# A change to a kernel

A Trainium2 kernel in raw Bass. Each change is traced through the code before it is run; then its result is given, and at the end why.

## The inputs

From the reference program:

~~~python
kernel_name = 'mk_conv_preact_d4_conv_nchw16_29c659'
~~~

The reference program's inputs, by name, type and shape:

~~~text
x: float32 [1, 16, 2048, 2048]
L0_conv_weights: float32 [15, 16, 16]
L0_conv_bias: float32 [15]
L1_conv_weights: float32 [15, 16, 16]
L1_conv_bias: float32 [15]
L2_conv_weights: float32 [15, 16, 16]
L2_conv_bias: float32 [15]
L3_conv_weights: float32 [15, 16, 16]
L3_conv_bias: float32 [15]
~~~

## The kernel

This version passes the check below. Parts that the changes do not touch are left out, as marked.

~~~python
import itertools
from contextlib import ExitStack
import numpy as np
import concourse.bass as bass
from concourse import mybir
LAYERS = 4
CH = 16
BLK = 128
PAIR = 2 * CH
SUB = 4
RANGE = 64
WROWS = 2
WIDE = PAIR * WROWS
COLS = BLK // WIDE
CHUNKS = RANGE // WROWS
REGIONS = CHUNKS // COLS
BANK_REGIONS = 4
MARKS = 2
DATA = PAIR * SUB
EIGHT = 2 * DATA + MARKS * COLS
VW = RANGE // SUB // 2 * EIGHT
QUAD = 4
HALF_AT = 16
BY_STRIP = 2
V_SLOTS = 2 * QUAD
ROWS = 6 * CH
FEATS = 5 * CH
EPS = 1e-5
U_, V_, E_, B_, P_, Q_ = (slice(CH * k, CH * k + CH) for k in range(6))
# ... lines 30 to 44 left out
        def left(xyz):
            x, y, z = xyz
            return (count[0] - x - y, count[1] - 3 + x, count[2] - z, count[3] - 6 + z + y)
# ... lines 48 to 65 left out
def pair_tiles(n):
    return [tile for group in quads(n)[0] for tile in group]
def quad_ranges(n):
    return [list(dict.fromkeys(piece[2] for tile in group for piece in tile)) for group in quads(n)[0]]
def strips(n):
    groups = n // SUB
    out = [[(0, 0, 0, n)]]
    for q in range(1, groups // 2):
        out.append([(0, q, SUB * q, n - SUB * q), (n - SUB * q, groups - q, n - SUB * q, SUB * q)])
    return out + [[(0, groups // 2, n // 2, n // 2)]]
# ... lines 76 to 104 left out
def as_units(z):
    count, _, n = z.shape
    twos = z[:count - 1].reshape(count // 2, 2, BLK, n).transpose(0, 2, 1, 3)
    return np.ascontiguousarray(twos).reshape(count // 2, BLK, 2 * n), np.ascontiguousarray(z[count - 1, :, 0:n // 2])
# ... lines 109 to 124 left out
def constants(n):
    eye = np.eye
# ... lines 127 to 133 left out
    same_group = (r % CH) // 2 == (o % CH) // 2
    energy = np.array([.5, .5, .5 / n, -.5 / n, .5, .5])
    centre = np.array([.5, 0, .5 / n, -.5 / n, 0, 0])
# ... lines 137 to 139 left out
    def gram_place(first, weight):
        m = np.zeros((BLK, FEATS))
        m[:, first:first + CH] = (v_chan[:, None] == np.arange(CH)) * -weight[:, None] / n
        return m
    def channel_spread(first, weight):
        m = np.zeros((FEATS, BLK))
        m[first:first + CH] = own_chan.T * weight / 2
        return m
    one = np.ones(BLK)
    pieces = {
        "ident": eye(BLK),
        "sub": (sub_of[:, None] == np.arange(SUB)).astype(np.float64),
        "v_sub": (v_sub[:, None] == np.arange(SUB)).astype(np.float64),
        "v_own": (part[:, None] % WROWS == np.arange(WROWS)).astype(np.float64),
        "pair": ((v_half * CH + v_chan)[:, None] == np.arange(PAIR)) / n,
        "mean": np.full((BLK, BLK), 1. / n),
        "gram_p": gram_place(3 * CH, one),
        "gram_q": gram_place(4 * CH, v_sign),
        "dia_scale": np.broadcast_to(np.where(f < 4 * CH, 1., -1.) / (2. * n * n), (BLK, FEATS)),
        "blocks": blocks,
        "block_scale": blocks * np.where(f < 3 * CH, 1. / n, -.5 / n),
        "feat_scale": np.where(f < 3 * CH, 1., .5)[:, None],
        "energy": same_group * energy[r // CH],
        "energy_mean": same_group * centre[r // CH],
        "centre": same_group * centre[r // CH] * (o < 4 * CH),
        "state": np.concatenate([eye(CH, FEATS), eye(CH, FEATS, CH), eye(CH, FEATS, 2 * CH), eye(CH, FEATS, 2 * CH),
                                 eye(CH, FEATS, 3 * CH), eye(CH, FEATS, 4 * CH)]),
        "state_t": np.concatenate([eye(CH, FEATS), eye(CH, FEATS, CH), eye(CH, FEATS, 2 * CH), eye(CH, FEATS, 2 * CH),
                                   eye(CH, FEATS, 3 * CH), eye(CH, FEATS, 4 * CH)]).T,
        "spread_p": channel_spread(3 * CH, one),
        "spread_q": channel_spread(4 * CH, sign),
        "spread_nq": channel_spread(4 * CH, -sign),
    }
    where, at = {}, 0
# ... lines 174 to 179 left out
def build(nc, n, v, twos, half, dia, dia_pair, weights, biases, const_f32, twos_out, half_out, out_dia, where):
    F32 = mybir.dt.float32
    ALU, ACT, AX = mybir.AluOpType, mybir.ActivationFunctionType, mybir.AxisListType
# ... lines 183 to 187 left out
    spans = quad_ranges(n)
# ... lines 189 to 194 left out
    BANK = min(512, n)
    banks = n // BANK
    quarter = n // 4
    ctx = ExitStack()
    with ctx:
        def sb(name, shape, dt=F32):
            return ctx.enter_context(nc.sbuf_tensor(name, shape, dt))
        def sem(name):
            return ctx.enter_context(nc.semaphore(name))
        Z_OWN = 15
# ... lines 205 to 209 left out
        after = min(V_SLOTS * VW // n, 8) // 2
        TWOS = own_twos + after
# ... lines 212 to 214 left out
        def home(u):
            if units[u] == (half_strip,):
                return half_buf, TWOS, 0
            d = units[u][0] // 2
            return two_buf[d % TWOS], d % TWOS, d // TWOS
        def stores_of(d):
            return 3 if d == 0 else 2 if d < BY_STRIP else 1
        def stored(d, turn):
            return 16 * (turn if d >= BY_STRIP else turn - 1 + stores_of(d))
        def strip_buf(u, k):
            return home(u)[0] if units[u] == (half_strip,) else home(u)[0][:, k * n:(k + 1) * n]
# ... lines 226 to 240 left out
        dia_cov = sb("dia_cov", [FEATS, FEATS])
        bias_sb = sb("bias_sb", [1, LAYERS, 15])
        beta = sb("beta", [1, LAYERS])
        step_m = sb("step_m", [97, LAYERS, ROWS])
        step_mean = sb("step_mean", [97, LAYERS, ROWS])
        state = sb("state", [ROWS, FEATS + 1])
        state_t = sb("state_t", [FEATS, ROWS])
        mean_row = sb("mean_row", [1, ROWS])
        m80 = sb("m80", [1, 2, FEATS])
        m_col = sb("m_col", [FEATS, 1])
        normed = sb("normed", [97, FEATS + 1])
        feat_sum = sb("feat_sum", [BLK, 3 * CH])
        rs = sb("rs", [BLK, 2, FEATS])
        phi = sb("phi", [FEATS, FEATS])
        prod = sb("prod", [ROWS, FEATS])
        col = sb("col", [ROWS, 8])
        mixer = sb("mixer", [BLK, SUB, PAIR])
        coef = sb("coef", [FEATS, 5, CH])
        coef_t = sb("coef_t", [FEATS, SUB, PAIR])
        krow = sb("krow", [1, CH])
# ... lines 261 to 278 left out
        ps = ctx.enter_context(nc.psum_tensor("ps", [BLK, 8, 512], F32))
        def regions(q):
            half = ps[:, q % 2 * 4:q % 2 * 4 + 4, 0:BANK_REGIONS * (WIDE + MARKS)]
            return half.rearrange("p b (m w) -> p b m w", m=BANK_REGIONS)
        late = slice(late_block * per_block, (late_block + 1) * per_block)
        dia_acc = ps[0:FEATS, 0, 512 - FEATS:512]
        def c(name):
            rows, at, width = where[name]
            return const[0:rows, at:at + width]
        ident, sub = c("ident"), c("sub")
        def chunk(s, k, marked):
            eight, odd = divmod(k // COLS, 2)
            at = DATA if odd and marked else DATA + MARKS * COLS if odd else 0
            wide = WIDE + MARKS if marked else WIDE
            first = s * VW + eight * EIGHT + at
            return early[:, first:first + wide * COLS].rearrange("p (e b) -> p e b", b=COLS)[:, :, k % COLS]
        def pairs_of(s):
            got = vbuf[:, s]
            return bass.AP(got.tensor, got.offset, [list(got.ap[0]), [SUB, PAIR], [EIGHT, RANGE // SUB // 2],
                                                    [DATA + MARKS * COLS, 2], [1, SUB]])
        v_in = [sem(f"v_in{s}") for s in range(V_SLOTS // 2)]
        z_in = [sem(f"z_in{s}") for s in range(TWOS + 1)]
        z_out = [sem(f"z_out{s}") for s in range(TWOS + 1)]
        const_in, dia_loaded, weights_in = sem("const_in"), sem("dia_loaded"), sem("weights_in")
        dia_scaled, dia_multiplied, dia_cov_done = sem("dia_scaled"), sem("dia_multiplied"), sem("dia_cov_done")
        gram_done, summed, sum_added = sem("gram_done"), sem("summed"), sem("sum_added")
        gram_staged, gram_added, rows_added = sem("gram_staged"), sem("gram_added"), sem("rows_added")
        spread_early, spread_late = sem("spread_early"), sem("spread_late")
        rs_done, ones_done = sem("rs_done"), sem("ones_done")
        place_done, matrices_in, beta_done = sem("place_done"), sem("matrices_in"), sem("beta_done")
        pool_own, dve_own = sem("pool_own"), sem("dve_own")
        to_pe, from_pe = sem("to_pe"), sem("from_pe")
        f2_ready, f2_done, root_in, root_out = sem("f2_ready"), sem("f2_done"), sem("root_in"), sem("root_out")
        terms_ready, col_term_done, row_term_done = sem("terms_ready"), sem("col_term_done"), sem("row_term_done")
        mixed, finished = sem("mixed"), sem("finished")
        half_mixed, half_finished = sem("half_mixed"), sem("half_finished")
        dia_ready, dia_taken, dia_out = sem("dia_ready"), sem("dia_taken"), sem("dia_out")
        block = ctx.enter_context(nc.Block())
        @block.sync
        def _(sp):
            def load(d):
                sp.dma_start(two_buf[d % TWOS], twos[d]).then_inc(z_in[d % TWOS], 16)
            for layer in range(LAYERS):
                sp.dma_start(wt[:, layer], weights[layer].rearrange("k c o -> c k o")).then_inc(weights_in, 16)
                sp.dma_start(bias_sb[:, layer], biases[layer].rearrange("(z k) -> z k", z=1)).then_inc(weights_in, 16)
            for t in range(0, len(tiles), 2):
                s = t % V_SLOTS
# ... lines 326 to 337 left out
            sp.dma_start(half_buf, half).then_inc(z_in[TWOS], 16)
            sp.wait_ge(gram_done, len(tiles))
            sp.wait_ge(summed, len(tiles))
            for d in range(own_twos, TWOS):
                load(d)
            sp.wait_ge(from_pe, 1)
            load(own_twos - 1)
            for d in range(TWOS, half_strip // 2):
                sp.wait_ge(z_out[d % TWOS], stored(d % TWOS, d // TWOS))
                load(d)
            for s in range(TWOS):
                sp.wait_ge(z_out[s], stored(s, len(range(s, half_strip // 2, TWOS))))
            sp.wait_ge(z_out[TWOS], 16)
            sp.wait_ge(dia_out, 16 * 4)
        @block.gpsimd
        def _(pool):
            own = [0]
            def link(ins):
                own[0] += 1
                ins.then_inc(pool_own, 1)
                pool.wait_ge(pool_own, own[0])
            def add_quad(q):
                got = stage[:, q % 2].rearrange("p (m e) w -> p m e w", e=2)
                total = gram_all[:, :, 0:WIDE].rearrange("p (m e) w -> p m e w", e=2)
                pool.wait_ge(gram_staged, q + 1)
                if q:
                    pool.wait_ge(rows_added, q)
# ... lines 365 to 370 left out
                if q == len(spans) - 1:
                    pool.wait_ge(rows_added, len(spans))
                    pool.wait_ge(matrices_in, 16 * 13)
                    nc.gpsimd.tensor_tensor(spread[:, late], row_sum[:, late].unsqueeze(2).to_broadcast([BLK, per_block, SUB]),
                                            c("v_sub").unsqueeze(1).to_broadcast([BLK, per_block, SUB]),
                                            ALU.mult).then_inc(spread_late, 1)
                if q:
                    pool.wait_ge(gram_added, q)
# ... lines 379 to 384 left out
            link(nc.gpsimd.memset(row_sum[:, :], 0.0))
            pool.wait_ge(weights_in, 16 * 2 * LAYERS)
            coefs, mean_coefs = place
            def w(k):
                return wt[:, :, k, :]
            def put(dst, a, b, op=ALU.add):
                link(nc.gpsimd.tensor_tensor(dst, a, b, op))
            def neg(dst, a):
                link(nc.gpsimd.tensor_scalar(dst, a, -1.0, None, ALU.mult))
            link(nc.gpsimd.memset(coefs, 0.0))
            link(nc.gpsimd.memset(mean_coefs, 0.0))
            UR, VR, ER, BR, PR, QR = range(6)
# ... lines 397 to 424 left out
            mb = mean_coefs
            def more(rb, cols, a, op=ALU.add):
                put(mb[:, :, rb, cols], mb[:, :, rb, cols], a, op)
            for rb, r, s_ in ((UR, R_RHO, S_RHO), (VR, R_GAM, S_GAM), (ER, R_DIA, S_DIA)):
# ... lines 429 to 443 left out
            own[0] += 1
            nc.gpsimd.tensor_tensor(mb[:, :, BR, E_], mb[:, :, BR, E_], td, ALU.subtract).then_inc(pool_own, 1)
            pool.wait_ge(pool_own, own[0])
            nc.gpsimd.memset(col[:, 7:8], 0.0).then_inc(place_done, 1)
            for t, tile in enumerate(tiles):
                pool.wait_ge(summed, t + 1)
# ... lines 450 to 459 left out
            add_quad(len(spans) - 1)
            pool.wait_ge(gram_added, len(spans))
            left = REGIONS // 2
            while left:
# ... lines 464 to 469 left out
            nc.gpsimd.tensor_tensor(rs[:, 0, 3 * CH:4 * CH], gram_own[:, 0:CH], gram_own[:, CH:], ALU.add)
            nc.gpsimd.tensor_tensor(rs[:, 1, 4 * CH:], gram_own[:, 0:CH], gram_own[:, CH:], ALU.subtract).then_inc(rs_done, 1)
            pool.wait_ge(to_pe, 1)
            nc.gpsimd.memset(ones, 1.0).then_inc(ones_done, 1)
        @block.scalar
        def _(act):
            for q in range(len(spans)):
                act.wait_ge(gram_done, QUAD * (q + 1))
                if q >= 2:
                    act.wait_ge(gram_added, q - 1)
                nc.scalar.activation(stage[:, q % 2].rearrange("p (b m) w -> p b m w", m=BANK_REGIONS),
                                     regions(q), ACT.Copy).then_inc(gram_staged, 1)
                if q == 1:
                    act.wait_ge(dia_multiplied, 1)
                    nc.scalar.activation(dia_cov[:, :], dia_acc, ACT.Copy).then_inc(dia_cov_done, 1)
                if q == 5:
                    act.wait_ge(place_done, 1)
                if 5 <= q < 17:
                    m, rb = divmod(q - 5, 6)
                    dst = (step_m, step_mean)[m]
                    act.dma_start(dst[rb * CH:(rb + 1) * CH], place[m][:, :, rb, :]).then_inc(matrices_in, 16)
                if q == 17:
                    act.wait_ge(beta_done, 1)
                    act.dma_start(step_mean[96:97], brow[:, :, :]).then_inc(matrices_in, 16)
                if q == max(len(spans) - 2, 17):
                    act.wait_ge(matrices_in, 16 * 13)
                    act.wait_ge(rows_added, len(spans) - late_quads)
                    for a in range(SUB):
                        for first, end in [p for p in ((0, late.start), (late.stop, groups)) if p[0] < p[1]]:
                            last = nc.scalar.activation(spread[:, first:end, a], row_sum[:, first:end], ACT.Copy,
                                                        scale=c("v_sub")[:, a:a + 1])
                    last.then_inc(spread_early, 1)
            def root(layer):
                act.wait_ge(root_in, layer + 1)
                nc.scalar.activation(col[:, 4:5], col[:, 3:4], ACT.Sqrt).then_inc(root_out, 1)
            root(0)
            act.wait_ge(f2_ready, 1)
            for b in range(banks):
                last = nc.scalar.activation(f2[:, b * BANK:(b + 1) * BANK], ps[0:FEATS, 4 + b, 0:BANK], ACT.Copy,
                                            scale=c("feat_scale"))
            last.then_inc(f2_done, 1)
            for layer in range(1, LAYERS):
                root(layer)
            for b in range(banks):
                act.wait_ge(terms_ready, 2 + b)
                nc.scalar.activation(col_term[:, b * BANK:(b + 1) * BANK], ps[:, 4 + b, 0:BANK],
                                     ACT.Copy).then_inc(col_term_done, 1)
            for p, (u, k, q) in enumerate(order):
                buf, s, _ = home(u)
                if p == 0:
                    act.wait_ge(half_finished, 1)
                    act.dma_start(twos_out[0][:, 0:n // 2], buf[:, 0:n // 2]).then_inc(z_out[s], 16)
                    act.wait_ge(finished, 1)
                    act.dma_start(twos_out[0][:, n // 2:n], buf[:, n // 2:n]).then_inc(z_out[s], 16)
                elif u < BY_STRIP:
                    act.wait_ge(finished, p + 1)
                    act.dma_start(twos_out[u][:, k * n:(k + 1) * n], strip_buf(u, k)).then_inc(z_out[s], 16)
                elif k == len(units[u]) - 1:
                    act.wait_ge(finished, p + 1)
                    act.dma_start(half_out if s == TWOS else twos_out[units[u][0] // 2], buf).then_inc(z_out[s], 16)
                if q == half_strip:
                    act.wait_ge(dia_taken, 1)
                    for m in range(4):
                        act.dma_start(out_dia[m], dia_sb[32 * m:32 * m + CH, :]).then_inc(dia_out, 16)
        @block.vector
        def _(dve):
            own = [0]
            def link(ins):
                own[0] += 1
                ins.then_inc(dve_own, 1)
                dve.wait_ge(dve_own, own[0])
            tt = nc.vector.tensor_tensor
            for t in range(len(tiles)):
                s = t % V_SLOTS
                dve.wait_ge(v_in[s // 2], 16 * (t // V_SLOTS + 1))
                if t >= sums:
                    dve.wait_ge(sum_added, t - sums + 1)
                nc.vector.tensor_reduce(
                    part_sum[:, t % sums],
                    pairs_of(s), AX.XYZ, ALU.add).then_inc(summed, 1)
                if t == 4:
                    dve.wait_ge(const_in, 16)
                    dve.wait_ge(dia_loaded, 32)
                    tt(dia2s[:, :, :], dia2[:, :, :], c("dia_scale").unsqueeze(1).to_broadcast([BLK, nb, FEATS]),
                       ALU.mult).then_inc(dia_scaled, 1)
                    nc.vector.tensor_copy(f1[:, :, 2 * CH:3 * CH], dia_in[:, :, :])
                    nc.vector.tensor_reduce(feat_sum[:, 2 * CH:], dia_in[:, :, :].rearrange("p b c -> p c b"), AX.X, ALU.add)
                    nc.vector.tensor_copy(state[:, 0:FEATS], c("state"))
                    link(nc.vector.tensor_copy(state_t[:, :], c("state_t")))
                if t == 8:
                    dve.wait_ge(weights_in, 16 * 2 * LAYERS)
                    link(nc.vector.tensor_reduce(beta[:, :], bias_sb[:, :, :], AX.X, ALU.add))
                    link(nc.vector.memset(brow[:, :, :], 0.0))
                    nc.vector.tensor_copy(brow[:, :, 0:4 * CH],
                                          beta[:, :].unsqueeze(2).to_broadcast([1, LAYERS, 4 * CH])).then_inc(beta_done, 1)
                    link(nc.vector.memset(rs[:, :, :], 0.0))
                    link(nc.vector.memset(normed[:, :], 0.0))
                    nc.vector.memset(normed[96:97, FEATS:FEATS + 1], 1.0)
                    nc.vector.memset(m80[:, :, :], 0.0)
                    link(nc.vector.memset(mean_row[:, :], 0.0))
                if t == 12:
                    dve.wait_ge(dia_cov_done, 1)
                    link(tt(dia_cov[:, :], dia_cov[:, :], c("blocks"), ALU.mult))
            dve.wait_ge(matrices_in, 16 * 13)
            dve.wait_ge(sum_added, len(tiles))
            dve.wait_ge(from_pe, 1)
            by_row = ps[:, 0, 0:nb * PAIR].rearrange("p (b c) -> p b c", c=PAIR)
            nc.vector.scalar_tensor_tensor(f1[:, :, 0:CH], col_sum[:, :, CH:], 1.0 / n, by_row[:, :, 0:CH],
# ... lines 578 to 580 left out
            nc.vector.tensor_reduce(feat_sum[:, 0:2 * CH], f1[:, :, 0:2 * CH].rearrange("p b c -> p c b"), AX.X,
                                    ALU.add).then_inc(to_pe, 1)
            dve.wait_ge(to_pe, 1)
            dve.wait_ge(from_pe, 2)
            mean = ps[:, 2, 0:3 * CH]
            link(tt(f1[:, :, 0:3 * CH], f1[:, :, 0:3 * CH], mean.unsqueeze(1).to_broadcast([BLK, nb, 3 * CH]),
                    ALU.subtract))
            tt(f1[:, :, 3 * CH:4 * CH], f1[:, :, 0:CH], f1[:, :, CH:2 * CH], ALU.add)
            tt(f1[:, :, 4 * CH:], f1[:, :, 0:CH], f1[:, :, CH:2 * CH], ALU.subtract).then_inc(to_pe, 1)
            for k in range(2):
                nc.vector.tensor_copy(mean_row[:, 2 * k * CH:2 * (k + 1) * CH].rearrange("p (r c) -> p r c", r=2),
                                      mean[0:1, 2 * k * CH:(2 * k + 1) * CH].unsqueeze(1).to_broadcast([1, 2, CH]))
            nc.vector.tensor_copy(m80[:, 0, 3 * CH:4 * CH], mean[0:1, 0:CH])
            nc.vector.tensor_scalar(m80[:, 1, 3 * CH:4 * CH], mean[0:1, 0:CH], 2.0 * n, None,
                                    ALU.mult).then_inc(to_pe, 1)
            dve.wait_ge(from_pe, 3)
            nc.vector.tensor_copy(state[:, FEATS:], ps[0:ROWS, 0, 0:1])
            nc.vector.tensor_copy(m_col[:, :], ps[0:FEATS, 0, 1:2])
            link(tt(phi[:, :], ps[0:FEATS, 3, 0:FEATS], c("block_scale"), ALU.mult))
            tt(phi[:, :], phi[:, :], dia_cov[:, :], ALU.add).then_inc(to_pe, 1)
            pe_in, pe_out = 4, 3
            for layer in range(LAYERS):
                dve.wait_ge(from_pe, pe_out + 1)
                link(tt(col[:, 0:1], state[:, FEATS:], ps[0:ROWS, 0, 0:1], ALU.subtract))
                link(tt(col[:, 1:2], col[:, 0:1], col[:, 0:1], ALU.mult))
                link(tt(prod[:, :], state[:, 0:FEATS], ps[0:ROWS, 1, 0:FEATS], ALU.mult))
                nc.vector.tensor_reduce(col[:, 2:3], prod[:, :], AX.X, ALU.add).then_inc(to_pe, 1)
                dve.wait_ge(from_pe, pe_out + 2)
                nc.vector.tensor_scalar(col[:, 3:4], ps[0:ROWS, 2, 0:1], EPS, None, ALU.add).then_inc(root_in, 1)
                dve.wait_ge(root_out, layer + 1)
                link(nc.vector.reciprocal(col[:, 5:6], col[:, 4:5]))
                link(tt(col[:, 2:3], col[:, 5:6], col[:, 5:6], ALU.mult))
                link(tt(col[:, 2:3], col[:, 2:3], col[:, 3:4], ALU.mult))
                link(nc.vector.tensor_scalar(col[:, 2:3], col[:, 2:3], -0.5, 1.5, ALU.mult, ALU.add))
                link(tt(col[:, 5:6], col[:, 5:6], col[:, 2:3], ALU.mult))
                nc.vector.tensor_scalar(normed[0:ROWS, 0:FEATS], state[:, 0:FEATS], col[:, 5:6], None, ALU.mult)
                tt(normed[0:ROWS, FEATS:], col[:, 0:1], col[:, 5:6], ALU.mult).then_inc(to_pe, 1)
                dve.wait_ge(from_pe, pe_out + 3)
                tt(state[:, :], state[:, :], ps[0:ROWS, 3, 0:FEATS + 1], ALU.add)
                tt(mean_row[:, :], mean_row[:, :], ps[0:1, 2, 256:256 + ROWS], ALU.add)
                tt(state_t[:, :], state_t[:, :], ps[0:FEATS, 0, 256:256 + ROWS], ALU.add).then_inc(to_pe, 1)
                pe_in, pe_out = pe_in + 3, pe_out + 3
            dve.wait_ge(to_pe, pe_in)
            tt(coef[:, 3], state_t[:, V_], state_t[:, P_], ALU.subtract)
            link(tt(coef[:, 4], state_t[:, U_], state_t[:, P_], ALU.subtract))
            tt(coef[:, 0], coef[:, 3], state_t[:, Q_], ALU.add)
            tt(coef[:, 2], coef[:, 3], state_t[:, Q_], ALU.add)
            link(tt(coef[:, 1], coef[:, 4], state_t[:, Q_], ALU.subtract))
            nc.vector.tensor_copy(coef_t[:, :, :], coef[:, 0:2].rearrange("f h c -> f (h c)").unsqueeze(1).to_broadcast(
                [FEATS, SUB, PAIR])).then_inc(to_pe, 1)
            dve.wait_ge(from_pe, pe_out + 1)
            link(tt(krow[:, :], mean_row[:, U_], ps[0:1, 2, 0:CH], ALU.subtract))
            nc.vector.tensor_copy(k_all.rearrange("z (r c) -> z r c", c=CH),
                                  krow[:, :].unsqueeze(1).to_broadcast([1, BLK // CH, CH])).then_inc(to_pe, 1)
            tt(mixer[:, :, :], ps[:, 0, 0:PAIR].unsqueeze(1).to_broadcast([BLK, SUB, PAIR]),
               sub.unsqueeze(2).to_broadcast([BLK, SUB, PAIR]), ALU.mult).then_inc(to_pe, 1)
            dve.wait_ge(terms_ready, 1)
            link(nc.vector.tensor_copy(k_col[:, :], ps[:, 2, 64:65]))
            nc.vector.tensor_scalar(row_term[:, :], ps[:, 3, 0:groups], k_col[:, :], None, ALU.add).then_inc(row_term_done, 1)
            dve.wait_ge(row_term_done, 1)
            dve.wait_ge(col_term_done, banks)
            for p, (u, k, q) in enumerate(order):
                buf, first = strip_buf(u, k), 4 * (p % 2)
                acc = ps[:, first:first + banks, 0:BANK]
                if p == 0:
                    dve.wait_ge(half_mixed, 1)
                    nc.vector.scalar_tensor_tensor(
                        buf[:, 0:n // 2].rearrange("p (b w) -> p b w", w=BANK), acc[:, 0:banks // 2], row_term[:, 0:1],
                        col_term[:, 0:n // 2].rearrange("p (b w) -> p b w", w=BANK), ALU.add,
                        ALU.add).then_inc(half_finished, 1)
                dve.wait_ge(mixed, p + 1)
                for at, g, j, width in todo[q] if p else [(n // 2, 0, n // 2, n // 2)]:
                    done = 0
                    while done < width:
                        b, off = divmod(at + done, BANK)
                        rest = width - done
                        if off == 0 and rest >= BANK:
                            wide = rest // BANK
                            ins = nc.vector.scalar_tensor_tensor(
                                buf[:, at + done:at + done + wide * BANK].rearrange("p (b w) -> p b w", b=wide),
                                acc[:, b:b + wide], row_term[:, g:g + 1],
                                col_term[:, j + done:j + done + wide * BANK].rearrange("p (b w) -> p b w", b=wide),
# ... lines 663 to 671 left out
                if q == half_strip:
                    dve.wait_ge(dia_ready, 1)
                    for m in range(4):
                        last = nc.vector.tensor_copy(dia_sb[32 * m:32 * m + CH, :],
# ... lines 676 to 678 left out
        def _(pe):
            mm = nc.tensor.matmul
            def quad(parity, turn):
                for slot in range(QUAD * parity, QUAD * parity + QUAD):
                    opens, closes = slot % QUAD == 0, slot % QUAD == QUAD - 1
                    if slot % 2 == 0:
                        pe.wait_ge(v_in[slot // 2], 16 * (turn + 1))
                    for k in range(CHUNKS):
                        m, lane = k // COLS, k % COLS * WIDE
                        last = mm(regions(parity)[lane:lane + WIDE, m // BANK_REGIONS, m % BANK_REGIONS],
                                  chunk(slot, k, False), chunk(slot, k, True),
                                  start=opens and m % BANK_REGIONS == 0,
                                  stop=closes and m % BANK_REGIONS == BANK_REGIONS - 1)
                    last.then_inc(gram_done, 1)
            quad(0, 0)
            quad(1, 0)
            pe.wait_ge(gram_staged, 1)
            pe.wait_ge(dia_scaled, 1)
            for b in range(nb):
                last = mm(dia_acc, dia2s[:, b], dia2[:, b], start=b == 0, stop=b == nb - 1)
            last.then_inc(dia_multiplied, 1)
            pe.wait_ge(dia_cov_done, 1)
            with pe.Fori(1, len(spans) // 2) as turn:
                pe.wait_ge(gram_staged, 2 * turn - 1)
                quad(0, turn)
                pe.wait_ge(gram_staged, 2 * turn)
                quad(1, turn)
            moving = const[:, 0:256].bitcast(mybir.dt.bfloat16)
            def spin(count, bank):
                for _ in range(count):
                    mm(ps[:, bank, 0:512], moving[:, 0:BLK], moving, start=True, stop=True)
            def by_rows(b):
                for h in range(2):
                    first = b * per_block + h * per_block // 2
                    last = mm(ps[64 * h:64 * h + 64, 0, b * PAIR:(b + 1) * PAIR],
                              spread[:, first:first + per_block // 2].rearrange("p g a -> p (g a)"),
                              c("pair"), start=True, stop=True)
                return last
            one = ident[0:1, 0:1]
            pe.wait_ge(gram_staged, len(spans) - 1)
            pe.wait_ge(spread_early, 1)
            for b in range(nb):
                if b != late_block:
                    by_rows(b)
            spin(3, 1)
            pe.wait_ge(spread_late, 1)
            by_rows(late_block).then_inc(from_pe, 1)
            spin(6, 1)
            pe.wait_ge(to_pe, 1)
            mm(ps[:, 2, 0:3 * CH], c("mean"), feat_sum[:, :], start=True, stop=True).then_inc(from_pe, 1)
            spin(9, 1)
            pe.wait_ge(to_pe, 2)
            cov = ps[0:FEATS, 3, 0:FEATS]
            for b in range(nb):
                mm(cov, f1[:, b], f1[:, b], start=b == 0, stop=False)
            pe.wait_ge(to_pe, 3)
            mm(ps[0:ROWS, 0, 0:1], mean_row[:, :], one, start=True, stop=True)
            mm(ps[0:FEATS, 0, 1:2], m80[:, 0], one, start=True, stop=True)
            mm(cov, m80[:, 1], m80[:, 0], start=False, stop=False)
            pe.wait_ge(rs_done, 1)
            mm(cov, c("gram_p"), rs[:, 0], start=False, stop=False)
            mm(cov, c("gram_q"), rs[:, 1], start=False, stop=True).then_inc(from_pe, 1)
            spin(3, 1)
            pe_in = 4
            for layer in range(LAYERS):
                if layer > 1:
                    spin(3, 7)
                pe.wait_ge(to_pe, pe_in)
                mm(ps[0:ROWS, 0, 0:1], c("centre"), state[:, FEATS:], start=True, stop=True)
                mm(ps[0:ROWS, 1, 0:FEATS], state_t[:, :], phi[:, :], start=True, stop=True).then_inc(from_pe, 1)
                if layer == 1:
                    pe.wait_ge(f2_done, 1)
                if layer:
                    spin(3, 7)
                pe.wait_ge(to_pe, pe_in + 1)
                mm(ps[0:ROWS, 2, 0:1], c("energy"), col[:, 2:3], start=True, stop=False)
                mm(ps[0:ROWS, 2, 0:1], c("energy_mean"), col[:, 1:2], start=False, stop=True).then_inc(from_pe, 1)
                if layer:
                    spin(9, 7)
                else:
                    pe.wait_ge(gram_staged, len(spans))
                    for b in range(nb):
                        last = nc.tensor.transpose(ps[0:FEATS, 4 + b * BLK // BANK, b * BLK % BANK:b * BLK % BANK + BLK],
                                                   f1[:, b], ident)
                    last.then_inc(f2_ready, 1)
                pe.wait_ge(to_pe, pe_in + 2)
                mm(ps[0:ROWS, 3, 0:FEATS], step_m[0:ROWS, layer], normed[0:ROWS, 0:FEATS], start=True, stop=True)
                mm(ps[0:ROWS, 3, FEATS:FEATS + 1], step_mean[:, layer], normed[:, FEATS:], start=True, stop=True)
                mm(ps[0:1, 2, 256:256 + ROWS], normed[:, FEATS:], step_mean[:, layer], start=True, stop=True)
                mm(ps[0:FEATS, 0, 256:256 + ROWS], normed[0:ROWS, 0:FEATS], step_m[0:ROWS, layer],
                   start=True, stop=True).then_inc(from_pe, 1)
                pe_in += 3
            spin(3, 7)
            pe.wait_ge(to_pe, pe_in)
            mm(ps[0:1, 2, 0:CH], m_col[:, :], state_t[:, P_], start=True, stop=True)
            mm(ps[:, 0, 0:CH], c("spread_p"), state_t[:, P_], start=True, stop=False)
            mm(ps[:, 0, 0:CH], c("spread_q"), state_t[:, Q_], start=False, stop=True)
            mm(ps[:, 0, CH:PAIR], c("spread_p"), state_t[:, P_], start=True, stop=False)
            mm(ps[:, 0, CH:PAIR], c("spread_nq"), state_t[:, Q_], start=False, stop=True).then_inc(from_pe, 1)
            pe.wait_ge(to_pe, pe_in + 1)
            by_sub = f2.rearrange("f (g a) -> f g a", a=SUB)
            for a in range(SUB):
                mm(ps[PAIR * a:PAIR * a + PAIR, 3, 0:groups], coef[:, 1:3].rearrange("f h c -> f (h c)"), by_sub[:, :, a],
                   start=True, stop=True)
            pe.wait_ge(to_pe, pe_in + 2)
            mm(ps[:, 2, 64:65], k_all, one, start=True, stop=True).then_inc(terms_ready, 1)
            for b in range(banks):
                mm(ps[:, 4 + b, 0:BANK], coef_t[:, :, :].rearrange("f a m -> f (a m)"), f2[:, b * BANK:(b + 1) * BANK],
                   start=True, stop=True).then_inc(terms_ready, 1)
            pe.wait_ge(to_pe, pe_in + 3)
            for p, (u, k, q) in enumerate(order):
                buf, first = strip_buf(u, k), 4 * (p % 2)
                _, s, turn = home(u)
                width = sum(s_[3] for s_ in todo[q])
                if p == 0:
                    pe.wait_ge(row_term_done, 1)
                elif p == 1:
                    pe.wait_ge(col_term_done, banks)
                else:
                    pe.wait_ge(finished, p - 1)
                    if order[p - 2][2] == half_strip:
                        pe.wait_ge(dia_taken, 1)
                pe.wait_ge(z_in[s], 16 * (turn + 1))
                for at in range(0, width, BANK):
                    piece = min(BANK, width - at)
                    last = mm(ps[:, first + at // BANK, 0:piece], mixer[:, :, :].rearrange("p a m -> p (a m)"),
                              buf[:, at:at + piece], start=True, stop=True)
                    if p == 0 and at + BANK == n // 2:
                        last.then_inc(half_mixed, 1)
                last.then_inc(mixed, 1)
                if q == half_strip:
                    pe.wait_ge(ones_done, 1)
                    for m in range(4):
                        dst = ps[32 * m:32 * m + CH, first + 3, 0:quarter]
                        mm(dst, state_t[:, E_], f2[:, m * quarter:(m + 1) * quarter], start=True, stop=False)
                        last = mm(dst, mean_row[:, E_], ones[:, 0:quarter], start=False, stop=True)
                    last.then_inc(dia_ready, 1)
def kernel(x, **inputs):
    import concourse.bacc as bacc
# ... lines 818 to 820 left out
    def dram(name, a):
        arrays[name] = a
        aps[name] = nc.dram_tensor(name, a.shape, mybir.dt.from_np(a.dtype), kind="ExternalInput").ap()
        return aps[name]
# ... lines 825 to 841 left out
    twos_out = nc.dram_tensor("out", twos_in.shape, mybir.dt.float32, kind="ExternalOutput").ap()
    half_out = nc.dram_tensor("half_out", half_in.shape, mybir.dt.float32, kind="ExternalOutput").ap()
    out_dia = nc.dram_tensor("out_dia", (4, CH, n // 4), mybir.dt.float32, kind="ExternalOutput").ap()
# ... lines 845 to 848 left out
~~~

## The check

Each version is built for the chip and then run in the instruction-level simulator with its race detector on. The run must end, and the outputs must be finite and agree with the reference within bounds. A version can fail by a data race, a semaphore race, a deadlock, NaN or inf, wrong values, a read of memory that it has not written, or a refusal by the build. The simulator fills memory that was never written with NaN and refuses most reads of bytes that still belong to an earlier tile.

## Change 1, to the kernel above

~~~diff
--- before.py
+++ after.py
@@ -157,11 +157,12 @@
         "gram_q": gram_place(4 * CH, v_sign),
         "dia_scale": np.broadcast_to(np.where(f < 4 * CH, 1., -1.) / (2. * n * n), (BLK, FEATS)),
         "blocks": blocks,
+        "eps": np.full((ROWS, 1), EPS),
         "block_scale": blocks * np.where(f < 3 * CH, 1. / n, -.5 / n),
         "feat_scale": np.where(f < 3 * CH, 1., .5)[:, None],
         "energy": same_group * energy[r // CH],
         "energy_mean": same_group * centre[r // CH],
-        "centre": same_group * centre[r // CH] * (o < 4 * CH),
+        "centre": eye(ROWS) - same_group * centre[r // CH] * (o < 4 * CH),
         "state": np.concatenate([eye(CH, FEATS), eye(CH, FEATS, CH), eye(CH, FEATS, 2 * CH), eye(CH, FEATS, 2 * CH),
                                  eye(CH, FEATS, 3 * CH), eye(CH, FEATS, 4 * CH)]),
         "state_t": np.concatenate([eye(CH, FEATS), eye(CH, FEATS, CH), eye(CH, FEATS, 2 * CH), eye(CH, FEATS, 2 * CH),
@@ -248,7 +249,7 @@
         mean_row = sb("mean_row", [1, ROWS])
         m80 = sb("m80", [1, 2, FEATS])
         m_col = sb("m_col", [FEATS, 1])
-        normed = sb("normed", [97, FEATS + 1])
+        normed = sb("normed", [97, FEATS + LAYERS])
         feat_sum = sb("feat_sum", [BLK, 3 * CH])
         rs = sb("rs", [BLK, 2, FEATS])
         phi = sb("phi", [FEATS, FEATS])
@@ -308,7 +309,7 @@
         place_done, matrices_in, beta_done = sem("place_done"), sem("matrices_in"), sem("beta_done")
         pool_own, dve_own = sem("pool_own"), sem("dve_own")
         to_pe, from_pe = sem("to_pe"), sem("from_pe")
-        f2_ready, f2_done, root_in, root_out = sem("f2_ready"), sem("f2_done"), sem("root_in"), sem("root_out")
+        f2_ready, f2_done, root_out = sem("f2_ready"), sem("f2_done"), sem("root_out")
         terms_ready, col_term_done, row_term_done = sem("terms_ready"), sem("col_term_done"), sem("row_term_done")
         mixed, finished = sem("mixed"), sem("finished")
         half_mixed, half_finished = sem("half_mixed"), sem("half_finished")
@@ -500,8 +501,8 @@
                                                         scale=c("v_sub")[:, a:a + 1])
                     last.then_inc(spread_early, 1)
             def root(layer):
-                act.wait_ge(root_in, layer + 1)
-                nc.scalar.activation(col[:, 4:5], col[:, 3:4], ACT.Sqrt).then_inc(root_out, 1)
+                act.wait_ge(from_pe, 4 * layer + 5)
+                nc.scalar.activation(col[:, 4:5], ps[0:ROWS, 2, 0:1], ACT.Sqrt, bias=c("eps")).then_inc(root_out, 1)
             root(0)
             act.wait_ge(f2_ready, 1)
             for b in range(banks):
@@ -564,7 +565,7 @@
                                           beta[:, :].unsqueeze(2).to_broadcast([1, LAYERS, 4 * CH])).then_inc(beta_done, 1)
                     link(nc.vector.memset(rs[:, :, :], 0.0))
                     link(nc.vector.memset(normed[:, :], 0.0))
-                    nc.vector.memset(normed[96:97, FEATS:FEATS + 1], 1.0)
+                    nc.vector.memset(normed[96:97, FEATS:], 1.0)
                     nc.vector.memset(m80[:, :, :], 0.0)
                     link(nc.vector.memset(mean_row[:, :], 0.0))
                 if t == 12:
@@ -598,28 +599,33 @@
             nc.vector.tensor_copy(m_col[:, :], ps[0:FEATS, 0, 1:2])
             link(tt(phi[:, :], ps[0:FEATS, 3, 0:FEATS], c("block_scale"), ALU.mult))
             tt(phi[:, :], phi[:, :], dia_cov[:, :], ALU.add).then_inc(to_pe, 1)
-            pe_in, pe_out = 4, 3
             for layer in range(LAYERS):
-                dve.wait_ge(from_pe, pe_out + 1)
-                link(tt(col[:, 0:1], state[:, FEATS:], ps[0:ROWS, 0, 0:1], ALU.subtract))
-                link(tt(col[:, 1:2], col[:, 0:1], col[:, 0:1], ALU.mult))
-                link(tt(prod[:, :], state[:, 0:FEATS], ps[0:ROWS, 1, 0:FEATS], ALU.mult))
-                nc.vector.tensor_reduce(col[:, 2:3], prod[:, :], AX.X, ALU.add).then_inc(to_pe, 1)
-                dve.wait_ge(from_pe, pe_out + 2)
-                nc.vector.tensor_scalar(col[:, 3:4], ps[0:ROWS, 2, 0:1], EPS, None, ALU.add).then_inc(root_in, 1)
+                done = 4 * layer + 3
+                dve.wait_ge(from_pe, done + 1)
+                own[0] += 1
+                tt(prod[:, :], state[:, 0:FEATS], ps[0:ROWS, 1, 0:FEATS], ALU.mult).then_inc(dve_own, 1)
+                nc.vector.tensor_copy(col[:, 0:1], ps[0:ROWS, 0, 0:1])
+                dve.wait_ge(dve_own, own[0])
+                own[0] += 1
+                nc.vector.tensor_reduce(col[:, 2:3], prod[:, :], AX.X, ALU.add).then_inc(dve_own, 1)
+                tt(col[:, 1:2], ps[0:ROWS, 0, 0:1], col[:, 0:1], ALU.mult).then_inc(to_pe, 1)
+                dve.wait_ge(from_pe, done + 2)
                 dve.wait_ge(root_out, layer + 1)
-                link(nc.vector.reciprocal(col[:, 5:6], col[:, 4:5]))
-                link(tt(col[:, 2:3], col[:, 5:6], col[:, 5:6], ALU.mult))
-                link(tt(col[:, 2:3], col[:, 2:3], col[:, 3:4], ALU.mult))
-                link(nc.vector.tensor_scalar(col[:, 2:3], col[:, 2:3], -0.5, 1.5, ALU.mult, ALU.add))
-                link(tt(col[:, 5:6], col[:, 5:6], col[:, 2:3], ALU.mult))
-                nc.vector.tensor_scalar(normed[0:ROWS, 0:FEATS], state[:, 0:FEATS], col[:, 5:6], None, ALU.mult)
-                tt(normed[0:ROWS, FEATS:], col[:, 0:1], col[:, 5:6], ALU.mult).then_inc(to_pe, 1)
-                dve.wait_ge(from_pe, pe_out + 3)
-                tt(state[:, :], state[:, :], ps[0:ROWS, 3, 0:FEATS + 1], ALU.add)
-                tt(mean_row[:, :], mean_row[:, :], ps[0:1, 2, 256:256 + ROWS], ALU.add)
+                nc.vector.reciprocal(col[:, 5:6], col[:, 4:5])
+                link(nc.vector.tensor_scalar(col[:, 3:4], ps[0:ROWS, 2, 0:1], EPS, -0.5, ALU.add, ALU.mult))
+                link(nc.vector.scalar_tensor_tensor(col[:, 7:8], col[:, 5:6], col[:, 3:4], col[:, 5:6], ALU.mult, ALU.mult))
+                link(nc.vector.scalar_tensor_tensor(col[:, 6:7], col[:, 7:8], 1.5, col[:, 5:6], ALU.add, ALU.mult))
+                nc.vector.tensor_scalar(normed[0:ROWS, 0:FEATS], state[:, 0:FEATS], col[:, 6:7], None, ALU.mult)
+                tt(normed[0:ROWS, FEATS + layer:FEATS + layer + 1], col[:, 0:1], col[:, 6:7], ALU.mult).then_inc(to_pe, 1)
+                dve.wait_ge(from_pe, done + 3)
                 tt(state_t[:, :], state_t[:, :], ps[0:FEATS, 0, 256:256 + ROWS], ALU.add).then_inc(to_pe, 1)
-                pe_in, pe_out = pe_in + 3, pe_out + 3
+                dve.wait_ge(from_pe, done + 4)
+                if layer < LAYERS - 1:
+                    tt(state[:, :], state[:, :], ps[0:ROWS, 3, 0:FEATS + 1], ALU.add).then_inc(to_pe, 1)
+                else:
+                    own[0] += 1
+                    tt(mean_row[:, :], mean_row[:, :], ps[0:1, 6, 0:ROWS], ALU.add).then_inc(dve_own, 1)
+            pe_in, pe_out = 4 * LAYERS + 3, 4 * LAYERS + 3
             dve.wait_ge(to_pe, pe_in)
             tt(coef[:, 3], state_t[:, V_], state_t[:, P_], ALU.subtract)
             link(tt(coef[:, 4], state_t[:, U_], state_t[:, P_], ALU.subtract))
@@ -638,7 +644,7 @@
             link(nc.vector.tensor_copy(k_col[:, :], ps[:, 2, 64:65]))
             nc.vector.tensor_scalar(row_term[:, :], ps[:, 3, 0:groups], k_col[:, :], None, ALU.add).then_inc(row_term_done, 1)
             dve.wait_ge(row_term_done, 1)
-            dve.wait_ge(col_term_done, banks)
+            dve.wait_ge(col_term_done, banks // 2)
             for p, (u, k, q) in enumerate(order):
                 buf, first = strip_buf(u, k), 4 * (p % 2)
                 acc = ps[:, first:first + banks, 0:BANK]
@@ -648,6 +654,7 @@
                         buf[:, 0:n // 2].rearrange("p (b w) -> p b w", w=BANK), acc[:, 0:banks // 2], row_term[:, 0:1],
                         col_term[:, 0:n // 2].rearrange("p (b w) -> p b w", w=BANK), ALU.add,
                         ALU.add).then_inc(half_finished, 1)
+                    dve.wait_ge(col_term_done, banks)
                 dve.wait_ge(mixed, p + 1)
                 for at, g, j, width in todo[q] if p else [(n // 2, 0, n // 2, n // 2)]:
                     done = 0
@@ -739,35 +746,41 @@
             mm(cov, c("gram_p"), rs[:, 0], start=False, stop=False)
             mm(cov, c("gram_q"), rs[:, 1], start=False, stop=True).then_inc(from_pe, 1)
             spin(3, 1)
-            pe_in = 4
             for layer in range(LAYERS):
-                if layer > 1:
-                    spin(3, 7)
-                pe.wait_ge(to_pe, pe_in)
-                mm(ps[0:ROWS, 0, 0:1], c("centre"), state[:, FEATS:], start=True, stop=True)
-                mm(ps[0:ROWS, 1, 0:FEATS], state_t[:, :], phi[:, :], start=True, stop=True).then_inc(from_pe, 1)
+                ready = 4 * layer + 4
+                pe.wait_ge(to_pe, ready - 1 if layer else ready)
+                mm(ps[0:ROWS, 1, 0:FEATS], state_t[:, :], phi[:, :], start=True, stop=True)
+                pe.wait_ge(to_pe, ready)
+                mm(ps[0:ROWS, 0, 0:1], c("centre"), state[:, FEATS:], start=True, stop=True).then_inc(from_pe, 1)
+                if layer == 0:
+                    pe.wait_ge(gram_staged, len(spans))
                 if layer == 1:
                     pe.wait_ge(f2_done, 1)
-                if layer:
-                    spin(3, 7)
-                pe.wait_ge(to_pe, pe_in + 1)
+                if layer == LAYERS - 1:
+                    for k in range(layer):
+                        mm(ps[0:1, 6, 0:ROWS], normed[:, FEATS + k:FEATS + k + 1], step_mean[:, k], start=k == 0, stop=False)
+                spin(4, 7)
+                pe.wait_ge(to_pe, ready + 1)
                 mm(ps[0:ROWS, 2, 0:1], c("energy"), col[:, 2:3], start=True, stop=False)
                 mm(ps[0:ROWS, 2, 0:1], c("energy_mean"), col[:, 1:2], start=False, stop=True).then_inc(from_pe, 1)
                 if layer:
-                    spin(9, 7)
+                    spin(5, 7)
                 else:
-                    pe.wait_ge(gram_staged, len(spans))
                     for b in range(nb):
                         last = nc.tensor.transpose(ps[0:FEATS, 4 + b * BLK // BANK, b * BLK % BANK:b * BLK % BANK + BLK],
                                                    f1[:, b], ident)
                     last.then_inc(f2_ready, 1)
-                pe.wait_ge(to_pe, pe_in + 2)
-                mm(ps[0:ROWS, 3, 0:FEATS], step_m[0:ROWS, layer], normed[0:ROWS, 0:FEATS], start=True, stop=True)
-                mm(ps[0:ROWS, 3, FEATS:FEATS + 1], step_mean[:, layer], normed[:, FEATS:], start=True, stop=True)
-                mm(ps[0:1, 2, 256:256 + ROWS], normed[:, FEATS:], step_mean[:, layer], start=True, stop=True)
+                pe.wait_ge(to_pe, ready + 2)
+                mean_col = normed[:, FEATS + layer:FEATS + layer + 1]
                 mm(ps[0:FEATS, 0, 256:256 + ROWS], normed[0:ROWS, 0:FEATS], step_m[0:ROWS, layer],
                    start=True, stop=True).then_inc(from_pe, 1)
-                pe_in += 3
+                if layer < LAYERS - 1:
+                    mm(ps[0:ROWS, 3, 0:FEATS], step_m[0:ROWS, layer], normed[0:ROWS, 0:FEATS], start=True, stop=True)
+                    mm(ps[0:ROWS, 3, FEATS:FEATS + 1], step_mean[:, layer], mean_col, start=True,
+                       stop=True).then_inc(from_pe, 1)
+                else:
+                    mm(ps[0:1, 6, 0:ROWS], mean_col, step_mean[:, layer], start=False, stop=True).then_inc(from_pe, 1)
+            pe_in = 4 * LAYERS + 3
             spin(3, 7)
             pe.wait_ge(to_pe, pe_in)
             mm(ps[0:1, 2, 0:CH], m_col[:, :], state_t[:, P_], start=True, stop=True)
@@ -782,19 +795,19 @@
                    start=True, stop=True)
             pe.wait_ge(to_pe, pe_in + 2)
             mm(ps[:, 2, 64:65], k_all, one, start=True, stop=True).then_inc(terms_ready, 1)
-            for b in range(banks):
+            def col_terms(b):
                 mm(ps[:, 4 + b, 0:BANK], coef_t[:, :, :].rearrange("f a m -> f (a m)"), f2[:, b * BANK:(b + 1) * BANK],
                    start=True, stop=True).then_inc(terms_ready, 1)
+            for b in range(banks // 2):
+                col_terms(b)
             pe.wait_ge(to_pe, pe_in + 3)
             for p, (u, k, q) in enumerate(order):
                 buf, first = strip_buf(u, k), 4 * (p % 2)
                 _, s, turn = home(u)
                 width = sum(s_[3] for s_ in todo[q])
-                if p == 0:
-                    pe.wait_ge(row_term_done, 1)
-                elif p == 1:
+                if p == 1:
                     pe.wait_ge(col_term_done, banks)
-                else:
+                elif p:
                     pe.wait_ge(finished, p - 1)
                     if order[p - 2][2] == half_strip:
                         pe.wait_ge(dia_taken, 1)
@@ -805,6 +818,9 @@
                               buf[:, at:at + piece], start=True, stop=True)
                     if p == 0 and at + BANK == n // 2:
                         last.then_inc(half_mixed, 1)
+                        for b in range(banks // 2, banks):
+                            col_terms(b)
+                        pe.wait_ge(row_term_done, 1)
                 last.then_inc(mixed, 1)
                 if q == half_strip:
                     pe.wait_ge(ones_done, 1)
~~~

### Trace

1. The diff in order.
- `constants`: adds `"eps"` [96,1]; `"centre"` becomes identity minus the old matrix.
- `normed` widens from 81 to 84 columns, and its row 96 is set to 1 in all four mean columns.
- `root_in` goes. `root` waits on `from_pe` and reads PSUM bank 2 with bias `c("eps")`.
- The DVE layer loop is rewritten around `col`, `prod`, `dve_own` and four `from_pe`/`to_pe` counts per layer.
- `mean_row` is updated once, from bank 6.
- DVE begins the output loop after `banks // 2` column terms.
- The PE layer loop is reordered, with `spin(4, 7)` in layer 0.
- The last `col_terms` and the `row_term_done` wait move inside output p = 0.

2. Do the counts agree? Before the loop both `to_pe` = 4 and `from_pe` = 3 are reached. In layer 0, PE waits 4 and posts 4. DVE posts `to_pe` 5, PE posts `from_pe` 5, and ACT waits 4*0+5 = 5. DVE posts 6, PE posts 6 and 7, and DVE posts 7 (`state_t`) and 8 (`state`). Layer 1 has `ready` = 8 and waits 7, then 8. In layer 3 `ready` = 16: PE posts 16, 17, 18, 19 and DVE posts 17, 18, 19. Both tails use 19. DVE's later wait `pe_out + 1` = 20 is met by the `spread_nq` matmul. `to_pe` and `from_pe` are each raised by compute instructions of one engine, and each post traced comes before the wait that needs it, so neither a cycle nor a semaphore race appears on them.

3. Is the arithmetic the same? `centre` as stationary operand now yields state − C.T·state, which is the old `col[:, 0:1]`. With v = variance + EPS, `col[:, 3:4]` = −0.5v, `col[:, 7:8]` = y·(−0.5v)·y, and `col[:, 6:7]` = (that + 1.5)·y. This is the old Newton step. Pool's memset of `col[:, 7:8]` posts `place_done`, ACT waits for it, and `matrices_in` brings that order to DVE. The values agree.

4. Is ACT's root read legal and ordered? Bank 2 holds the energy sums when `from_pe` reaches 5. PE then works in banks 4 to 7 and waits `to_pe` 6. DVE reads bank 2 only after `root_out`. The bias is a [96,1] SBUF pointer on the same rows, and DVE's const wait precedes the `to_pe` chain. The placement of `eps` is in left-out lines of `constants`. The constants appended after `blocks` lie beyond the first 256 columns used by `moving`. No collision occurs.

5. Do PE and DVE meet in banks 0, 1 or 3? After `from_pe` 6, DVE adds from bank 0 while PE writes bank 3. At `to_pe` 7 PE writes bank 1, whose earlier reader `prod` finished before `to_pe` 5. Bank 0 is rewritten only after `to_pe` 8, when both DVE adds are done. The Trainium skill says matmuls complete in program order, so the later increment covers the preceding matmul.

6. Could `spin(4, 7)` in layer 0 overwrite Gram data? `pe.wait_ge(gram_staged, len(spans))` now stands before it. In layer 1 `f2_done` precedes the spin, so ACT has finished reading the transposes.

7. Does the bank 6 accumulation hold? At layer 3, k = 0 starts it, k = 1 and 2 add, and the final matmul adds with `start=False`. Between them PE writes banks 7 and 2 and, for `state_t`, bank 0, so no start clears bank 6. Columns 80, 81 and 82 of `normed` were written in earlier layers, and row 96 is 1. DVE reads bank 6 after `from_pe` 19. Its increment is covered by the first `link` after the loop, before `krow` reads `mean_row` and before `to_pe` 20. Omitting the last `state` update is harmless, since the tail uses `state_t`.

8. Tail, with four banks: PE writes terms to banks 4 and 5, then output banks 0 and 1, posts `half_mixed`, writes terms to 6 and 7, and waits `row_term_done` before banks 2 and 3. DVE's reads of 2 and 3 are then over. DVE's first half needs column terms 0 and 1 only, hence count 2, and it waits for all four before the second half. p = 1 waits all four before entering bank 4. This ordering is sound.

9. Same-engine dependencies in the new DVE block, by increment:
`tt(prod[:, :], ...).then_inc(dve_own, 1)`, then `nc.vector.tensor_copy(col[:, 0:1], ps[0:ROWS, 0, 0:1])` with no increment, then `dve.wait_ge(dve_own, own[0])`. If `own[0]` is N after the product, the wait is for N and proves only the product complete. The reduce of `prod` is therefore covered. The copy comes after the product, so N does not cover it.

10. What then orders `tt(col[:, 1:2], ps[0:ROWS, 0, 0:1], col[:, 0:1], ALU.mult)` behind the copy? The reduce posts N+1, but no wait for N+1 stands between it and this read. The next wait is `dve.wait_ge(from_pe, done + 2)`, after the read. In layer 0 the bytes are column 0 of `col` on partitions 0 to 95, written by the copy and read two DVE instructions later. The same pattern repeats in layers 1, 2 and 3.

11. Does the reduce between them order the pair? The Trainium skill says DRAIN does not make a same-engine read-after-write safe. It also reports that one intervening DVE op removed the stale read in its measurements. So silicon may well give right values here, but that is an observed distance, not a completion wait. A detector working from waits sees the copy and the read unordered. The old block used `link` on exactly this write of `col[:, 0:1]`.

12. The other new pairs: `reciprocal` writes `col[:, 5:6]` without an increment, but the following linked `tensor_scalar` completes later and its wait covers it. Columns 7 and 6 are each linked. The later read of `col[:, 0:1]` for `normed` follows those links. Only the step 10 pair stands open.

13. Forecast: counts, banks, values and the tail hold. The one open place is the read of `col[:, 0:1]` after an unwaited copy, first met in layer 0 on every schedule. A data race report is the likeliest end; a pass remains possible if the detector accepts the intervening reduce as order.

Verdict before the run: it fails with a data race (chance of passing: 36 in 100).

### Result

The version failed with a data race.

~~~text
RaceCondition: Single-core race (core 0)
READ(col) without proper synchronization with prior op WRITE(col) which is DVE instruction #294, but this READ is only synchronized with DVE instructions through #293.
Prior Instruction I-3503 : DVE TensorCopy out=[dt.float32@col_set:[[8, 96], [1, 1]]] in=[dt.float32@ps_set:[[4096, 96], [1, 1]]] 
Current Instruction I-3506 : DVE TensorTensor out=[dt.float32@col_set+1:[[8, 96], [1, 1]]] in=[dt.float32@ps_set:[[4096, 96], [1, 1]], dt.float32@col_set:[[8, 96], [1, 1]]] op=AluOpType.mult  update:S[to_pe]++1
~~~

## Trying a fix

Steps 9 and 10 found it. WRITE(col), instruction #294 (I-3503), is the unincremented copy into `col[:, 0:1]`; the wait proves only the product, #293. I-3506 is the multiply that reads the column. The repair needs a wait covering both copy and product.

~~~diff
--- before.py
+++ after.py
@@ -604,6 +604,6 @@
                 dve.wait_ge(from_pe, done + 1)
                 own[0] += 1
-                tt(prod[:, :], state[:, 0:FEATS], ps[0:ROWS, 1, 0:FEATS], ALU.mult).then_inc(dve_own, 1)
-                nc.vector.tensor_copy(col[:, 0:1], ps[0:ROWS, 0, 0:1])
+                tt(prod[:, :], state[:, 0:FEATS], ps[0:ROWS, 1, 0:FEATS], ALU.mult)
+                nc.vector.tensor_copy(col[:, 0:1], ps[0:ROWS, 0, 0:1]).then_inc(dve_own, 1)
                 dve.wait_ge(dve_own, own[0])
                 own[0] += 1
~~~

With the increment on the copy, the existing `dve_own` wait is met only once the copy is done, and the product before it completes earlier on the same engine. The reduce of `prod` and the multiply by `col[:, 0:1]` are then both covered in all four layers. The number of increments is unchanged, so no later wait shifts. The remaining risk is a second fault in the reordered PE loop or the output tail that the first report hid. Chance of passing: 88 in 100.

The patched version passed the check.

The pass confirms that the copy was the open place and that no second fault lay behind it in the simulator; the patched version was not run on a chip. The patch cures the fault: the read of `col[:, 0:1]` now follows a wait for the increment that its writer posts. It orders slightly more than the fault needs: the reduce of `prod` now waits for the copy too, which it does not read.

## Why change 1 failed

The deciding rule behind the message: a read needs a wait that reaches its writer, and on the same engine too it needs such a wait or an explicit drain. Before the change `link` gave the write of `col[:, 0:1]` its own increment and wait.

Harm on a chip is unclear. In the Trainium skill's measurements one intervening DVE op removed the stale read, and the reduce stands between; the failing code was not run on a chip.

The trace in hindsight. The forecast before the run was right, and steps 9 and 10 decided it. Step 11 rightly kept the measured effect of one intervening op apart from a completion wait. Step 4's place for the constants rests on the left-out layout, and step 8's "with four banks" on an unprinted `n`. The pass of the patched version settles, for the simulator, the doubts about counts, `root`, bank 6 and the tail, since the patch leaves those lines as they were, the unincremented `reciprocal` of step 12 included.

To carry over. When a linked chain of VectorE instructions is opened up to interleave independent work, match each same-engine read with a compute instruction's increment that a wait before it reaches, directly or through another engine's waits, and check that the writer was issued no later than the instruction carrying that increment; or put an explicit drain between the writer and the read.
